# A change to a kernel

A Trainium2 kernel in raw Bass. Each change is traced through the code before it is run; then its result is given, and at the end why.

## The inputs

The reference program's inputs, by name, type and shape:

~~~text
x: float32 [4, 512, 512]
ctx_1024: float32 [4, 512, 256]
L0_attn_w_qkv: float32 [512, 1536]
L0_attn_w_o: float32 [512, 512]
L0_xattn_in_proj_w: float32 [512, 256]
L0_xattn_conv_w: float32 [512, 4]
L0_xattn_conv_b: float32 [512]
L0_xattn_x_proj_w: float32 [48, 512]
L0_xattn_dt_proj_w: float32 [512, 16]
L0_xattn_dt_proj_b: float32 [512]
L0_xattn_A_log: float32 [512, 16]
L0_xattn_D: float32 [512]
L0_ffn_w_fc: float32 [2048, 512]
L0_ffn_w_proj: float32 [512, 2048]
~~~

## The kernel

This version passes the check below. Parts that the changes do not touch are left out, as marked.

~~~python
from contextlib import ExitStack
import concourse.bass as bass
from concourse import mybir
F32 = mybir.dt.float32
F32R = mybir.dt.float32r
BF16 = mybir.dt.bfloat16
ALU = mybir.AluOpType
ACT = mybir.ActivationFunctionType
AX = mybir.AxisListType
P = 128
B, L, DM = 4, 512, 512
NH, HD = 16, 32
HALF = HD // 2
DC, DS, DR, TAPS = 256, 16, 16, 4
FF = 4 * DM
LT = L // P
ET = DM // P
KD = DM // P
KC = DC // P
FT = FF // P
EPS = 1e-5
EPS_Q = 1e-6
Q_B = 128.0
MASKED = -1e30
SLOTS = B * 8
CH = 256
STATES = B * DS
ENTRIES = DS + 1
HB_RING, BC_RING = 4, 4
XF = 8
P_AT = [0, 512, 1024, 896]
Q_AT = [0, 128, 384, 768]
P_W = 1280
STEP = 12
BATCH = DS * STEP
AHEAD = 12
SWITCH = 4
PATIENCE = 0.3
WEIGHT = {'pe': {'ln1b': 0,
# ... lines 40 to 119 left out
STATE = {'exp': [-3, 3], 'dbu': [-19.1, -14.1], 'scan': [0, 6], 'ht': [7.6, 8.8, 10, 11.2]}
SKIP = {'skip': [-9, -3.2], 'ht': [0.4, 1.4, 2.4, 3.4]}
ATTN = {'stack': [-11.6],
# ... lines 123 to 126 left out
QUOTIENT = {'on': [18], 'ot': [20]}
FRONT = [{'xload': [-187.4, -187, -184, -181.2],
# ... lines 129 to 142 left out
SSM_FRONT = [{'cload': [-199],
# ... lines 144 to 160 left out
ATTN_END = {'resid': [1.5], 'wo': [4, 6, 8, 10], 'ln2a': [15], 'ln2b': [18]}
SSM_END = {'gate': [23, 25.5, 28, 30.5],
# ... lines 163 to 165 left out
WEIGHTS = [{'fwload': [460.5, 482, 482.1, 482.3],
# ... lines 167 to 170 left out
TILE = {'fxload': [-32.6],
# ... lines 172 to 183 left out
FIRST_TILE = {'xa': [-13], 'xb': [-9.8], 'xc': [-6.8]}
PACE = {'slot': 18, 'ffn': 601.9, 'tile': 15, 'tail': 834, 'tail_step': 12, 'tail_load': -20}
def schedule():
    out = []
    def add(start, times, name=lambda kind, n: (kind, n)):
        for kind, at in times.items():
            out.extend((start + t, (kind, *name(kind, n))) for n, t in enumerate(at))
# ... lines 191 to 221 left out
W_KINDS = ("rot", "v", "wo")
W_ITEMS = [item for _, item in sorted(((t, x) for t, x in schedule() if x[0] in W_KINDS), key=lambda x: x[0])]
def chunk_uses():
    holds, number, last = [], {}, {}
    for item in W_ITEMS:
        kind, *a = item
        key = (kind, a[0], a[1])
        if key not in number:
            number[key] = len(holds)
            holds.append(a[1] + {"rot": 0, "v": 4, "wo": 6}[kind])
        last[number[key]] = item
    return holds, number, last
CHUNK, CHUNK_OF, LAST_USER = chunk_uses()
PARTS = ((0, 1, 2, 3), (2, 3, 0, 1))
T_NEEDS = [3, 3, 5, 5, 5]
EMPTIED_BY = {"ln1b": "act", "inproj": "act", "xproj": "act", "ct": "act", "dt": "act", "v": "act", "pv": "act",
              "ot": "act", "on": "dve", "rot": "dve", "wo": "dve"}
def y_reader(item):
    return "act" if item[0] == "ht" and item[1] % ENTRIES == 0 else "dve"
# ... lines 241 to 441 left out
TABLES = {"exp": "exp", "e": "exp", "dt": "exp", "silu": "silu", "gate": "silu", "fc": "gelu"}
# ... lines 443 to 448 left out
    before, ring = {}, {}
# ... lines 450 to 534 left out
ORDER = plan()
ORDER["pe"] = [x for item in ORDER["pe"] for x in ((("first", item), item) if item[0] in W_KINDS else (item,))]
def check_order():
    for items in ORDER.values():
        at = {item: n for n, item in enumerate(items)}
        for kind in {item[0] for item in items}:
            mine = [item for item in items if item[0] == kind]
            assert kind == "first" or mine == sorted(mine), kind
        if items is ORDER["pe"]:
            for p in range(SLOTS):
                assert at["s", p, 4] < at["t", p, 0] and (p == 0 or at["t", p - 1, 4] < at["s", p, 0])
            for g in range(SLOTS // 2):
                assert at["pv", 2 * g + 1] < at["on", g] < at["ot", g]
check_order()
TASK = {item: n for n, item in enumerate(x for x in ORDER["pe"] if x[0] in EMPTIED_BY)}
FREED = {}
# ... lines 551 to 553 left out
Y_ITEMS = [x for x in ORDER["pe"] if x[0] in ("ht", "gt", "wtot")]
Y_TURN = {item: n for n, item in enumerate(Y_ITEMS)}
Y_FREED = {}
# ... lines 557 to 559 left out
TURNS = [x for x in ORDER["pe"] if x[0] in ("xt", "ht_ffn")]
assert all([x for x in ORDER[e] if x[0] in ("xt", "ht_ffn")] == TURNS for e in ("act", "dve"))
TURN = {item: n for n, item in enumerate(TURNS)}
TR_BANK = [n % 2 if x[1] >= AHEAD else 0 for n, x in enumerate(TURNS)]
TR_BEFORE = [max((m for m in range(n) if TR_BANK[m] == bank), default=None) for n, bank in enumerate(TR_BANK)]
DOWN_BANK = [t % 2 if t >= AHEAD else 0 for t in range(B * LT)]
DOWN_BEFORE = [max((m for m in range(t) if DOWN_BANK[m] == bank), default=None) for t, bank in enumerate(DOWN_BANK)]
SCRATCH = [x[:3] for x in ORDER["pe"] if x[0] == "dt" or (x[0] == "rot" and x[3] == 0)]
def layer_kernel(nc, t_in, out):
    sems = {}
    with ExitStack() as ctx:
        base = [(nc.sbuf_base + 31) // 32 * 32]
        def sb(name, shape, dt=F32):
            size = 4 if dt in (F32, F32R) else 2
            n = size
            for d in shape[1:]:
                n *= d
            at = base[0]
            base[0] += (n + 31) // 32 * 32
            assert base[0] <= nc.sbuf_usable_end, (name, base[0], nc.sbuf_usable_end)
            return nc.alloc_sbuf_tensor_at(name, shape, dt, offset=at)
        def sem(name):
            sems[name] = ctx.enter_context(nc.semaphore(name))
            return sems[name]
        ident = sb("ident", [P, P])
        ones = sb("ones", [P, P])
        neg_half = sb("neg_half", [P, 4])
        phase_base = base[0]
        ident_r = sb("ident_r", [P, P], F32R)
# ... lines 589 to 636 left out
        x_pad = sb("x_pad", [P, 520])
        tmp = sb("tmp", [P, 4, L])
        hl = sb("hl", [P, 4, L], F32R)
        late = base[0]
# ... lines 641 to 685 left out
        ps = ctx.enter_context(nc.psum_tensor("ps", [P, 8, 512], F32))
        M = [ps[:, 0, :], ps[:, 1, :]]
        R = [ps[:, 2, :], ps[:, 3, :]]
        da = ps[:, 4:6, :]
        Y = [ps[:, 6, :], ps[:, 7, :]]
        UP = [ps[:, 2, :], ps[:, 3, :]]
        TR = [ps[:, 0, :], ps[:, 4, :]]
        DOWN = [ps[:, 1, :], ps[:, 5, :]]
        qk_d = nc.dram_tensor("qk_d", [B, 2, NH, 4, HALF, L], F32, kind="Internal").ap()
        bc_d = nc.dram_tensor("bc_d", [B, DS, L], F32, kind="Internal").ap()
        x2_d = nc.dram_tensor("x2_d", [B, LT, P, DM], F32, kind="Internal").ap()
# ... lines 697 to 705 left out
        x2_stored = [sem(f"x2_stored{i}") for i in range(LT)]
        pool_set = sem("pool_set")
        a_exp = sem("a_exp")
        a_ready = sem("a_ready")
# ... lines 710 to 739 left out
        act_own = sem("act_own")
        dve_own = sem("dve_own")
        fw_in = [[sem(f"fw_in{w}{c}") for c in range(4)] for w in range(2)]
        wsum_ready = sem("wsum_ready")
        tern_done = sem("tern_done")
        xf_in = [sem(f"xf_in{i}") for i in range(XF)]
        fx_var = sem("fx_var")
        fx_pow = sem("fx_pow")
        xq_done = sem("xq_done")
        tr_full = sem("tr_full")
        tr_hi = sem("tr_hi")
        tr_free = sem("tr_free")
        fc_full = sem("fc_full")
        gelu_done = sem("gelu_done")
        fh_var = sem("fh_var")
        fh_pow = sem("fh_pow")
        fh_nmr = sem("fh_nmr")
        hn_done = sem("hn_done")
        hq_done = sem("hq_done")
        proj_full = sem("proj_full")
        y_ready = sem("y_ready")
        y_stored = [sem("y_stored0"), sem("y_stored1")]
        CONSTS = {
            "basic": [(ident, t_in["ident"]), (small, t_in["small"])],
            "inproj": [(in_w, t_in["in_w"])],
            "rotary": [(cos, t_in["cos"]), (sin, t_in["sin"])],
            "scan": [(xp_w, t_in["xp_w"]), (dt_w, t_in["dt_w"])],
        }
        def consts(eng, *groups):
            for group in groups:
                eng.wait_ge(const_in[group], 16 * len(CONSTS[group]))
        def piece(j):
            i, h = divmod(j, 2)
            b, n = divmod(i, DS)
            return b, n, h, 2 * (ENTRIES * b + 1 + n) + h
        def y_filled(eng, item):
            eng.wait_ge(y_full, Y_TURN[item] + 1)
        def y_taken(eng, item):
            who, count = Y_FREED[item]
            eng.wait_ge(y_free[who], count)
        def y_bank(item):
            return Y[Y_TURN[item] % 2]
        def hb_free(eng, e):
            if e >= HB_RING:
                y_filled(eng, ("ht", (e - HB_RING) // 2, LT - 1))
        def delta_over(eng, b):
            eng.wait_ge(da_ready, 2 * DS * (b + 1))
        def attention_over(eng):
            emptied(eng, TASK["wo", B - 1, 1, 1])
            emptied(eng, TASK["pv", SLOTS - 1])
            emptied(eng, TASK["ot", SLOTS // 2 - 1])
        def freed(eng, n):
            if n >= 2:
                who, count = FREED[n - 2]
                eng.wait_ge(m_free[who], count)
        def emptied(eng, n):
            who, count = FREED[n]
            eng.wait_ge(m_free[who], count)
        def scratch_free(eng, item):
            n = SCRATCH.index(item)
            if n:
                kind = SCRATCH[n - 1][0]
                eng.wait_ge(lo_ready if kind == "rot" else delta_ready, sum(x[0] == kind for x in SCRATCH[:n]))
        def ring_free(r):
            if r >= 2:
                p, n = divmod(r - 2, 10)
                if n < 5:
                    nc.tensor.wait_ge(e_done, 5 * p + n + 1)
                else:
                    nc.tensor.wait_ge(p_ready, 5 * p + n - 4)
        def x2(t):
            return xf[:, t % XF, :] if t < AHEAD else xr[B - 1][:, t % LT, :]
        class Own:
            def __init__(self, eng, s):
                self.eng, self.s, self.n = eng, s, 0
            def done(self, ins):
                ins.then_inc(self.s, 1)
                self.n += 1
            def settle(self):
                self.eng.wait_ge(self.s, self.n)
        S_UNITS = [[(0, 3, 0)], [(0, 2, 0), (0, 0, 384)], [(0, 1, 0), (1, 1, 256)], [(1, 3, 0)],
                   [(1, 2, 0), (1, 0, 384)]]
        T_UNITS = [[(0, 0, 0)], [(0, 1, 0), (0, 3, 384)], [(1, 0, 0)], [(1, 1, 0), (1, 3, 384)],
                   [(0, 2, 0), (1, 2, 256)]]
        block = ctx.enter_context(nc.Block())
        @block.sync
        def _(sp):
            def load_chunk(c):
                sp.dma_start(w_ring[:, c % 2], t_in["w_attn"][CHUNK[c]]).then_inc(w_in[c % 2], 16)
            def load_consts(group):
                for dst, src in CONSTS[group]:
                    sp.dma_start(dst[:], src).then_inc(const_in[group], 16)
            for item in ORDER["sp"]:
                kind, *a = item
                if kind == "xload":
                    b, t = a
                    i = LT * b + t
                    if i >= 2:
                        sp.wait_ge(m_full, TASK["ln1b", (i - 2) // LT, (i - 2) % LT] + 1)
                    sp.dma_start(x_in[:, i % 2], t_in["x"][b, t]).then_inc(x_in_s[i % 2], 16)
                    if i == 1:
                        load_consts("basic")
                elif kind == "wload":
                    c, = a
                    if c >= 2:
                        sp.wait_ge(m_full, TASK[LAST_USER[c - 2]] + 1)
                    load_chunk(c)
                    if c < 2:
                        load_consts(("rotary", "scan")[c])
                elif kind == "cload":
                    b, = a
                    if b:
                        sp.wait_ge(m_full, TASK["inproj", b - 1, ET - 1] + 1)
                    sp.dma_start(ctx_in[:], t_in["ctx"][b]).then_inc(ctx_in_s, 16)
                    if b == 0:
                        load_consts("inproj")
                elif kind == "lo":
                    b, n = a
                    sp.wait_ge(lo_ready, 4 * b + n + 1)
                    for part in range(4):
                        heads = qk_d[b, n % 2, 8 * (n // 2):8 * (n // 2) + 8, part]
                        sp.dma_start(heads, hl[:, part, :].bitcast(F32)).then_inc(hl_stored, 16)
                elif kind == "xproj":
                    b, = a
                    emptied(sp, TASK["xproj", b])
                    sp.dma_start(bc_d[b], x_dbl[DR:DR + DS, :]).then_inc(bc_stored, 16)
                elif kind == "bcload":
                    i, = a
                    b, n = divmod(i, DS)
                    sp.wait_ge(bc_stored, 16 * (b + 1))
                    if i >= BC_RING:
                        sp.wait_ge(dbu_ready, 2 * (i - BC_RING + 1))
                    sp.dma_start(b_bc[:, i % BC_RING, :], bc_d[b, n, :].partition_broadcast(P))\
                        .then_inc(bc_in[i % BC_RING], 16)
                elif kind == "stack":
                    p, = a
                    b, sb_ = divmod(p, 8)
                    sp.wait_ge(hl_stored, 64 * (4 * b + 2 * (sb_ // 4) + 2))
                    if p >= 2:
                        sp.wait_ge(s_full, 5 * (p - 1))
                    for h in range(2):
                        head = 2 * sb_ + h
                        q = qk_d[b, 0, head].rearrange("s p n -> (s p) n")
                        k = qk_d[b, 1, head].rearrange("s p n -> (s p) n")
                        for dst, rows, src in ((q_st, (0, 64), q), (q_st, (64, 128), q), (k_st, (0, 64), k),
                                               (k_st, (64, 96), k[32:64]), (k_st, (96, 128), k[0:32])):
                            sp.dma_start(dst[rows[0]:rows[1], p % 2, h, :].bitcast(F32), src).then_inc(stack_in[p % 2], 16)
                elif kind == "resid":
                    b, = a
                    if b and b < B - 1:
                        for n in range(LT):
                            sp.wait_ge(x2_stored[n], 16 * b)
                    if b == B - 1:
                        sp.wait_ge(skip_ready, 2 * B)
                        sp.wait_ge(du_ready, ET * B)
                        sp.wait_ge(m_full, TASK["xproj", B - 1] + 1)
                    sp.dma_start(xr[b][:], t_in["x"][b].rearrange("t p n -> p t n")).then_inc(resid_in, 16)
                elif kind == "x2store":
                    b, t = a
                    sp.wait_ge(xadd_done, LT * b + t + 1)
                    sp.dma_start(x2_d[b, t], xr[b][:, t, :]).then_inc(x2_stored[t], 16)
                elif kind == "fwload":
                    w, n = a
                    c = PARTS[w][n]
                    if w == 0 and n == 0:
                        sp.wait_ge(m_full, TASK["v", B - 1, 1, 1] + 1)
                        sp.wait_ge(lo_ready, 4 * B)
                        sp.wait_ge(delta_ready, ET * B)
                        sp.wait_ge(hl_stored, 64 * 4 * B)
                        sp.wait_ge(conv_done, 3 * ET * B)
                    elif w and c >= 2:
                        sp.wait_ge(s_full, 5 * SLOTS)
                    elif w:
                        sp.wait_ge((da_ready, dbu_ready)[c], 2 * DS * (B - 1))
                    sp.dma_start(raw[w][:, c, :], t_in[("w_fc", "w_pr")[w]][:, FF * c:FF * c + FF])\
                        .then_inc(fw_in[w][c], 16)
                elif kind == "fxload":
                    t, = a
                    sp.wait_ge(x2_stored[t % LT], 16 * (t // LT + 1))
                    if t >= XF:
                        sp.wait_ge(y_ready, t - XF + 1)
                    else:
                        sp.wait_ge(m_full, TASK["pv", SLOTS - 1] + 1)
                    sp.dma_start(xf[:, t % XF, :], x2_d[t // LT, t % LT]).then_inc(xf_in[t % XF], 16)
                elif kind == "proj":
                    t, = a
                    sp.wait_ge(y_ready, t + 1)
                    sp.dma_start(out[t // LT, t % LT], y_out[:, t % 2, :]).then_inc(y_stored[t % 2], 16)
            for n in range(2):
                sp.wait_ge(y_stored[n], 16 * B * LT // 2)
        @block.gpsimd
        def _(pool):
            for ap, value in ((ones[:], 1.0), (neg_half[:], -0.5), (x_pad[:, 0:TAPS - 1], 0.0)):
                nc.gpsimd.memset(ap, value).then_inc(pool_set, 1)
            zeros = xn_t[:, 0, 0:P]
            nc.gpsimd.memset(zeros, 0.0).then_inc(pool_set, 1)
            pool.wait_ge(pool_set, 4)
            for ap, keep, fill, step in ((ident_r, ALU.not_equal, 1.0, -1), (mask_qk, ALU.is_ge, MASKED, -1)):
                nc.gpsimd.affine_select(out=ap[:], in_=zeros, compare_op=keep, fill=fill, base=0,
                                        pattern=[[step, P]], channel_multiplier=-step).then_inc(pool_set, 1)
            for kind, *a in ORDER["pool"]:
                if kind == "dbu":
                    j, = a
                    b, n, h, e = piece(j)
                    i = DS * b + n
                    pool.wait_ge(du_ready, ET * (b + 1))
                    pool.wait_ge(bc_in[i % BC_RING], 16 * (i // BC_RING + 1))
                    hb_free(pool, e)
                    nc.gpsimd.tensor_tensor(hb[:, e % HB_RING], du[b % 2][:, 2 * h:2 * h + 2, :],
                                            b_bc[:, i % BC_RING, :].unsqueeze(1).to_broadcast([P, 2, L]),
                                            ALU.mult).then_inc(dbu_ready, 1)
                elif kind == "du":
                    b, et = a
                    i = ET * b + et
                    pool.wait_ge(delta_ready, i + 1)
                    pool.wait_ge(u_ready, i + 1)
                    if b >= 2:
                        pool.wait_ge(dbu_ready, 2 * DS * (b - 1))
                    nc.gpsimd.tensor_tensor(du[b % 2][:, et, :], delta[b % 2][:, et, :], u[:, et, :], ALU.mult)\
                        .then_inc(du_ready, 1)
                elif kind == "rot":
                    b, n, _ = a
                    emptied(pool, TASK[(kind, *a)])
                    nc.gpsimd.tensor_tensor(tmp[:, 0, :], tmp[:, 0, :], tmp[:, 3, :], ALU.subtract)
                    nc.gpsimd.tensor_tensor(tmp[:, 1, :], tmp[:, 1, :], tmp[:, 2, :], ALU.add).then_inc(rot_done, 1)
                elif kind == "lo":
                    b, n = a
                    pool.wait_ge(hi_ready, 4 * b + n + 1)
                    nc.gpsimd.tensor_tensor(hl[:, 2:4, :], tmp[:, 0:2, :], hl[:, 0:2, :].bitcast(F32), ALU.subtract)\
                        .then_inc(lo_ready, 1)
                elif kind == "xadd":
                    b, t = a
                    pool.wait_ge(gate_ready, ET * (b + 1))
                    y_taken(pool, ("gt", b, ET - 1))
                    nc.gpsimd.tensor_tensor(xr[b][:, t, :], xr[b][:, t, :], y_acc[:, b % 2, t, :], ALU.add)\
                        .then_inc(xadd_done, 1)
                elif kind == "ln1a":
                    b, t = a
                    i = LT * b + t
                    pool.wait_ge(ln1_var, i + 1)
                    nc.gpsimd.tensor_tensor(rstd[:, i % 2], mv[:, i % 2, 1:2], neg_half[:, 0:1], ALU.pow)\
                        .then_inc(ln1_rstd, 1)
                elif kind == "ln2a":
                    b, = a
                    pool.wait_ge(ln2_var, b + 1)
                    nc.gpsimd.tensor_tensor(rstd2[:, b % 2], ve2[:], neg_half[:], ALU.pow).then_inc(ln2_rstd, 1)
                elif kind in ("xa", "xb"):
                    t, = a
                    n = (kind == "xb")
                    pool.wait_ge(fx_var, 2 * t + n + 1)
                    nc.gpsimd.tensor_tensor(fx[:, t % 4, 2 + n:3 + n], fx[:, t % 4, 4 + n:5 + n],
                                            neg_half[:, 0:1], ALU.pow).then_inc(fx_pow, 1)
                elif kind == "hstat":
                    t, = a
                    pool.wait_ge(fh_var, t + 1)
                    nc.gpsimd.tensor_tensor(fh[:, t % 4, 2:3], fh[:, t % 4, 4:5], neg_half[:, 0:1], ALU.pow)\
                        .then_inc(fh_pow, 1)
        @block.scalar
        def _(act):
            own = Own(act, act_own)
            consts(act, "basic")
            nc.scalar.preload_act_table_set("natural_log_exp_and_others")
            nc.scalar.activation(a_neg[:], a_log, ACT.Exp).then_inc(a_exp, 1)
            tables = "exp"
            act.wait_ge(pool_set, 6)
            for kind, *a in ORDER["act"]:
                if TABLES.get(kind, tables) == "exp" != tables:
                    nc.scalar.preload_act_table_set("natural_log_exp_and_others")
                    tables = "exp"
                elif kind in TABLES:
                    tables = TABLES[kind]
                if kind == "exp":
                    j, = a
                    b, n, h, e = piece(j)
                    act.wait_ge(a_ready, 1)
                    act.wait_ge(delta_ready, ET * b + 2 * h + 2)
                    if j:
                        act.wait_ge(scan_done, j)
                    else:
                        act.wait_ge(da_zero, 1)
                    for m in range(2):
                        et = 2 * h + m
                        ins = nc.scalar.activation(da[:, m, 1:L], delta[b % 2][:, et, 1:L], ACT.Exp,
                                                   scale=a_neg[:, et, n:n + 1])
                    ins.then_inc(da_ready, 1)
                elif kind == "skip":
                    b, h = a
                    e = 2 * ENTRIES * b + h
                    act.wait_ge(u_ready, ET * b + 2 * h + 2)
                    hb_free(act, e)
                    for m in range(2):
                        et = 2 * h + m
                        ins = nc.scalar.activation(hb[:, e % HB_RING, m, :], u[:, et, :], ACT.Copy,
                                                   scale=d_skip[:, et, :])
                    ins.then_inc(skip_ready, 1)
                elif kind == "ht":
                    r, tb = a
                    b, k = divmod(r, ENTRIES)
                    if k:
                        continue
                    y_filled(act, (kind, r, tb))
                    if b >= 2:
                        act.wait_ge(xadd_done, LT * (b - 1))
                    nc.scalar.activation(y_acc[:, b % 2, tb, :], y_bank((kind, r, tb)), ACT.Copy).then_inc(y_free["act"], 1)
                elif kind == "ln1b":
                    b, t = a
                    n = TASK[kind, b, t]
                    act.wait_ge(m_full, n + 1)
                    if b and t == 0:
                        act.wait_ge(m_full, TASK["v", b - 1, 1, 1] + 1)
                    nc.scalar.activation(xn_t[:, :, P * t:P * t + P], M[n % 2].rearrange("p (d k) -> p d k", d=KD),
                                         ACT.Copy).then_inc(m_free["act"], 1)
                elif kind == "inproj":
                    b, et = a
                    n = TASK[kind, b, et]
                    i = ET * b + et
                    act.wait_ge(m_full, n + 1)
                    if i:
                        act.wait_ge(conv_done, 3 * i)
                    if b:
                        act.wait_ge(skip_ready, 2 * b)
                        act.wait_ge(m_full, TASK["xproj", b - 1] + 1)
                        act.wait_ge(du_ready, ET * (b - 1) + et + 1)
                    nc.scalar.activation(u[:, et, :], M[n % 2], ACT.Identity, bias=conv_b[:, et, :],
                                         scale=conv_w[:, et, TAPS - 1:TAPS])
                    nc.scalar.activation(x_pad[:, TAPS - 1:TAPS - 1 + L], M[n % 2], ACT.Copy)\
                        .then_inc(m_free["act"], 1)
                elif kind == "silu":
                    b, et = a
                    act.wait_ge(conv_done, 3 * (ET * b + et + 1))
                    nc.scalar.activation(u[:, et, :], u[:, et, :], ACT.Silu).then_inc(u_ready, 1)
                elif kind == "xproj":
                    b, = a
                    n = TASK[kind, b]
                    act.wait_ge(m_full, n + 1)
                    if b:
                        act.wait_ge(bc_stored, 16 * b)
                        act.wait_ge(m_full, max(TASK["dt", b - 1, ET - 1], TASK["ct", b - 1]) + 1)
                    nc.scalar.activation(x_dbl[:], M[n % 2][0:DR + 2 * DS, :], ACT.Copy).then_inc(m_free["act"], 1)
                elif kind == "ct":
                    b, = a
                    n = TASK[kind, b]
                    act.wait_ge(m_full, n + 1)
                    if b >= 2:
                        y_taken(act, ("ht", ENTRIES * (b - 1) - 1, LT - 1))
                    nc.scalar.activation(ct[:, b % 2], M[n % 2][:, 0:LT * DS].rearrange("p (t n) -> p t n", t=LT),
                                         ACT.Copy).then_inc(m_free["act"], 1)
                elif kind == "dt":
                    b, et = a
                    n = TASK[kind, b, et]
                    act.wait_ge(m_full, n + 1)
                    scratch_free(act, ("dt", b, et))
                    nc.scalar.activation(tmp[:, 0, :], M[n % 2], ACT.Identity, bias=dt_b[:, et, :])\
                        .then_inc(m_free["act"], 1)
                    act.wait_ge(m_free["act"], FREED[n][1])
                    own.done(nc.scalar.activation(tmp[:, 1, :], tmp[:, 0, :], ACT.Abs))
                    own.settle()
                    own.done(nc.scalar.activation(tmp[:, 1, :], tmp[:, 1, :], ACT.Exp, scale=-1.0))
                    own.settle()
                    nc.scalar.activation(tmp[:, 2, :], tmp[:, 1, :], ACT.Ln, bias=1.0).then_inc(sp_ready, 1)
                elif kind == "hi":
                    b, n = a
                    i = 4 * b + n
                    act.wait_ge(rot_done, i + 1)
                    if i:
                        act.wait_ge(hl_stored, 64 * i)
                    nc.scalar.activation(hl[:, 0:2, :], tmp[:, 0:2, :], ACT.Copy).then_inc(hi_ready, 1)
                elif kind == "v":
                    b, c, tt = a
                    n = TASK[kind, b, c, tt]
                    act.wait_ge(m_full, n + 1)
                    if b:
                        act.wait_ge(m_full, TASK["pv", 8 * (b - 1) + 4 * c + 3] + 1)
                    nc.scalar.activation(v_sb[:, 2 * tt:2 * tt + 2, CH * c:CH * c + CH],
                                         M[n % 2].rearrange("p (t n) -> p t n", t=2), ACT.Copy)\
                        .then_inc(m_free["act"], 1)
                elif kind == "e":
                    p, n = a
                    b, sb_ = divmod(p, 8)
                    bank = R[(10 * p + n) % 2]
                    act.wait_ge(max_done, 5 * p + n + 1)
                    for h, i, col in S_UNITS[n]:
                        w = P * (i + 1)
                        ins = nc.scalar.activation(p_q[:, h, Q_AT[i]:Q_AT[i] + w], bank[:, col:col + w], ACT.Exp,
                                                   bias=m_col[:, i, h:h + 1],
                                                   accum_out=z_sum[:, b % 2, sb_ // 2, i, 2 * (sb_ % 2) + h:2 * (sb_ % 2) + h + 1])
                    ins.then_inc(e_done, 1)
                elif kind == "t":
                    p, n = a
                    bank = R[(10 * p + 5 + n) % 2]
                    act.wait_ge(t_full, 5 * p + n + 1)
                    if p:
                        act.wait_ge(m_full, TASK["pv", p - 1] + 1)
                    if n < 4:
                        dst = p_t[:, n // 2, 512 * (n % 2):512 * (n % 2) + 512]
                        src = bank
                    else:
                        dst = p_t[:, :, P_AT[2]:P_AT[2] + 256]
                        src = bank.rearrange("p (h n) -> p h n", h=2)
                    nc.scalar.activation(dst, src, ACT.Copy).then_inc(p_ready, 1)
                elif kind == "pv":
# ... lines 1141 to 1203 left out
        def _(pe):
            consts(pe, "basic")
            pe.wait_ge(pool_set, 6)
            def chunk_in(c):
                pe.wait_ge(w_in[c % 2], 16 * (c // 2 + 1))
            for kind, *a in ORDER["pe"]:
# ... lines 1210 to 1375 left out
                elif kind == "wtot":
# ... lines 1377 to 1379 left out
                    y_taken(pe, Y_ITEMS[q - 2])
                    nc.tensor.matmul(Y[q % 2][:, 0:4], ones[:], w_sum[:, w, :], start=True, stop=True)\
                        .then_inc(y_full, 1)
                elif kind in ("xt", "ht_ffn"):
# ... lines 1384 to 1429 left out
        def _(dve):
            own = Own(dve, dve_own)
            v = nc.vector
            dve.wait_ge(pool_set, 6)
            v.memset(da[:, :, 0:1], 0.0).then_inc(da_zero, 1)
            def scales(f, w):
                own.done(v.reciprocal(f[:, 9:10], f[:, 8:9]))
                own.done(v.tensor_scalar(f[:, 12:13], f[:, 8:9], gam_q[:, w:w + 1], None, ALU.mult))
                own.settle()
                own.done(v.tensor_scalar(f[:, 10:11], f[:, 9:10], Q_B, None, ALU.mult))
                own.settle()
            for kind, *a in ORDER["dve"]:
                if kind == "scan":
# ... lines 1443 to 1446 left out
                    h = hb[:, e % HB_RING].rearrange("p a n -> p (a n)")
                    v.tensor_tensor_scan(h, da.rearrange("p a n -> p (a n)"), h, 0.0, ALU.mult, ALU.add)\
                        .then_inc(scan_done, 1)
                elif kind == "ht":
# ... lines 1451 to 1460 left out
                    v.scalar_tensor_tensor(out=y, in0=y_bank((kind, r, tb)), scalar=ct[:, b % 2, tb, n:n + 1], in1=y,
                                           op0=ALU.mult, op1=ALU.add).then_inc(y_free["dve"], 1)
                elif kind == "ln1a":
                    b, t = a
# ... lines 1465 to 1472 left out
                elif kind == "ln1b":
# ... lines 1474 to 1476 left out
                    v.tensor_scalar(x_in[:, i % 2, :], x_in[:, i % 2, :], mv[:, i % 2, 0:1], rstd[:, i % 2],
                                    ALU.subtract, ALU.mult).then_inc(ln1_done, 1)
                elif kind == "inproj":
                    b, et = a
                    if b == 0 and et == 0:
                        consts(dve, "basic")
                        dve.wait_ge(a_exp, 1)
                        v.tensor_scalar(a_neg[:], a_neg[:], -1.0, None, ALU.mult).then_inc(a_ready, 1)
                    i = ET * b + et
                    emptied(dve, TASK[kind, b, et])
                    for tap in range(TAPS - 1):
                        if tap:
                            dve.wait_ge(conv_done, 3 * i + tap)
                        v.scalar_tensor_tensor(out=u[:, et, :], in0=x_pad[:, tap:tap + L],
                                               scalar=conv_w[:, et, tap:tap + 1], in1=u[:, et, :],
                                               op0=ALU.mult, op1=ALU.add).then_inc(conv_done, 1)
                elif kind == "delta":
                    b, et = a
# ... lines 1495 to 1499 left out
                    d = delta[b % 2][:, et, :]
                    own.done(v.tensor_scalar(d, tmp[:, 1, :], 1.0, 1.0, ALU.add, ALU.subtract))
                    own.settle()
                    own.done(v.tensor_tensor(d, tmp[:, 1, :], d, ALU.subtract))
                    own.settle()
                    own.done(v.tensor_tensor(d, d, tmp[:, 2, :], ALU.add))
                    own.settle()
                    v.scalar_tensor_tensor(out=d, in0=tmp[:, 0, :], scalar=0.0, in1=d, op0=ALU.max, op1=ALU.add)\
                        .then_inc(delta_ready, 1)
                elif kind == "rot" and a[2] == 0:
# ... lines 1510 to 1514 left out
                    dve.wait_ge(m_full, task + 1)
                    own.done(v.tensor_tensor(tmp[:, 0, :], bank, cos[:], ALU.mult))
                    v.tensor_tensor(tmp[:, 2, :], bank, sin[:], ALU.mult).then_inc(m_free["dve"], 1)
                elif kind == "rot":
                    b, n, _ = a
                    task = TASK[(kind, *a)]
                    bank = M[task % 2]
                    dve.wait_ge(m_full, task + 1)
                    v.tensor_tensor(tmp[:, 3, :], bank, sin[:], ALU.mult)
                    v.tensor_tensor(tmp[:, 1, :], bank, cos[:], ALU.mult).then_inc(m_free["dve"], 1)
                elif kind == "s":
                    p, n = a
# ... lines 1527 to 1536 left out
                elif kind == "on":
# ... lines 1538 to 1545 left out
                    v.tensor_tensor(o_n[:, g % 2].rearrange("p t (h c) -> p t h c", h=4),
                                    M[n % 2].rearrange("p (t h c) -> p t h c", t=LT, h=4),
                                    z.unsqueeze(3).to_broadcast([P, LT, 4, HD]), ALU.mult).then_inc(m_free["dve"], 1)
                elif kind == "wo":
                    b, c, tt = a
# ... lines 1551 to 1566 left out
                elif kind == "ln2b":
                    b, = a
                    dve.wait_ge(ln2_rstd, b + 1)
                    v.scalar_tensor_tensor(out=nmr2[:, b % 2], in0=mv2[:, :, 0], scalar=-1.0, in1=rstd2[:, b % 2],
                                           op0=ALU.mult, op1=ALU.mult).then_inc(ln2_ready, 1)
                elif kind == "gt":
                    b, et = a
                    y_taken(dve, ("ht", ENTRIES * (b + 1) - 1, LT - 1))
                    y_filled(dve, (kind, b, et))
                    dst = y_acc[:, b % 2, :, P * et:P * et + P]
                    v.tensor_tensor(dst, y_bank((kind, b, et)).rearrange("p (t n) -> p t n", t=LT), dst, ALU.mult)\
                        .then_inc(y_free["dve"], 1)
                elif kind == "wtot":
# ... lines 1580 to 1583 left out
                    y_taken(dve, (kind, w))
                    own.done(v.tensor_scalar(g, g, 1.0 / (DM * FF), None, ALU.mult))
                    own.settle()
                    own.done(v.tensor_scalar(thr[:, w:w + 1], g, EPS_Q, 0.5, ALU.add, ALU.mult))
                    own.done(v.tensor_scalar(nthr[:, w:w + 1], g, EPS_Q, -0.5, ALU.add, ALU.mult))
                    own.done(v.tensor_scalar(gam_q[:, w:w + 1], g, 1.0 / Q_B, None, ALU.mult))
                    own.settle()
                elif kind == "tern":
# ... lines 1592 to 1598 left out
                    v.scalar_tensor_tensor(out=dst, in0=raw[w][:, c, :], scalar=thr[:, w:w + 1], in1=low[:],
                                           op0=ALU.is_gt, op1=ALU.subtract).then_inc(tern_done, 1)
                elif kind == "xa":
                    t, = a
# ... lines 1603 to 1613 left out
                elif kind == "xb":
                    t, = a
                    f = fx[:, t % 4]
                    dve.wait_ge(fx_pow, 2 * t + 1)
                    own.done(v.tensor_scalar(f[:, 6:7], f[:, 1:2], f[:, 2:3], f[:, 2:3], ALU.mult, ALU.mult))
                    own.settle()
                    v.tensor_scalar(f[:, 5:6], f[:, 6:7], EPS_Q, None, ALU.add).then_inc(fx_var, 1)
                elif kind == "xc":
                    t, = a
                    f, x = fx[:, t % 4], xq[:, t % 2, :]
                    dve.wait_ge(fx_pow, 2 * t + 2)
                    own.done(v.tensor_scalar(f[:, 7:8], f[:, 2:3], f[:, 3:4], None, ALU.mult))
                    own.settle()
                    if t >= 2:
                        dve.wait_ge(tr_full, TURN["xt", t - 2] + 1)
                    else:
                        attention_over(dve)
                    own.done(v.tensor_scalar(x, x2(t), f[:, 0:1], f[:, 7:8], ALU.subtract, ALU.mult))
                    own.settle()
                    own.done(v.tensor_reduce(f[:, 8:9], x, AX.X, ALU.max, apply_absolute_value=True))
                    own.settle()
                    scales(f, 0)
                    v.tensor_scalar(x, x, f[:, 10:11], Q_B, ALU.mult, ALU.min).then_inc(xq_done, 1)
                elif kind in ("xt", "ht_ffn"):
                    t = a[0]
# ... lines 1639 to 1652 left out
                    v.scalar_tensor_tensor(out=dst, in0=TR[TR_BANK[tr]].rearrange("p (k n) -> p k n", n=P), scalar=-Q_B,
                                           in1=hi.bitcast(F32), op0=ALU.max, op1=ALU.subtract).then_inc(tr_free, 1)
                elif kind == "fc":
                    t, n = a
# ... lines 1657 to 1665 left out
                elif kind == "hnmr":
                    t, = a
                    f = fh[:, t % 4]
                    dve.wait_ge(fh_pow, t + 1)
                    v.tensor_scalar(f[:, 3:4], f[:, 0:1], f[:, 2:3], -1.0, ALU.mult, ALU.mult).then_inc(fh_nmr, 1)
                elif kind == "hn":
                    t, h = a
# ... lines 1673 to 1682 left out
                elif kind == "hq":
                    t, h = a
                    half = h_sb[:, t % 2, FF // 2 * h:FF // 2 * (h + 1)]
                    v.tensor_scalar(half, half, fh[:, t % 4, 10:11], Q_B, ALU.mult, ALU.min).then_inc(hq_done, 1)
                elif kind == "proj":
                    t, = a
# ... lines 1689 to 1691 left out
                    v.scalar_tensor_tensor(out=y_out[:, t % 2, :], in0=DOWN[DOWN_BANK[t]], scalar=fh[:, t % 4, 12:13],
                                           in1=x2(t), op0=ALU.mult, op1=ALU.add).then_inc(y_ready, 1)
def constants():
    import numpy as np
    pos = np.arange(L, dtype=np.float32)
    inv = (1.0 / np.float32(10000.0) ** (np.arange(0, HD, 2, dtype=np.float32) / np.float32(HD))).astype(np.float32)
    angle = np.tile((inv[:, None] * pos[None, :]).astype(np.float32), (P // HALF, 1))
    root = float(HD) ** -0.25
    return {
        "cos": (root * np.cos(angle)).astype(np.float32), "sin": (root * np.sin(angle)).astype(np.float32),
        "ident": np.eye(P, dtype=np.float32),
    }
def kernel(**inputs):
# ... lines 1705 to 1708 left out
    def rows(w):
        return w.reshape(w.shape[0] // P, P, w.shape[1]).transpose(1, 0, 2)
# ... lines 1711 to 1720 left out
    def cols(m):
        return m.reshape(ET, P, -1).transpose(1, 0, 2)
# ... lines 1723 to 1738 left out
    t_in = {k[3:]: nc.dram_tensor(k, v.shape, mybir.dt.from_np(v.dtype), kind="ExternalInput").ap()
            for k, v in arrays.items()}
    out = nc.dram_tensor("out_y", (B, LT, P, DM), F32, kind="ExternalOutput").ap()
# ... lines 1742 to 1745 left out
~~~

## The check

Each version is built for the chip and then run in the instruction-level simulator with its race detector on. The run must end, and the outputs must be finite and agree with the reference within bounds. A version can fail by a data race, a semaphore race, a deadlock, NaN or inf, wrong values, a read of memory that it has not written, or a refusal by the build. The simulator fills memory that was never written with NaN and refuses most reads of bytes that still belong to an earlier tile.

## Change 1, to the kernel above

~~~diff
--- before.py
+++ after.py
@@ -937,6 +937,8 @@
             for ap, keep, fill, step in ((ident_r, ALU.not_equal, 1.0, -1), (mask_qk, ALU.is_ge, MASKED, -1)):
                 nc.gpsimd.affine_select(out=ap[:], in_=zeros, compare_op=keep, fill=fill, base=0,
                                         pattern=[[step, P]], channel_multiplier=-step).then_inc(pool_set, 1)
+            pool.wait_ge(pool_set, 6)
+            nc.gpsimd.tensor_copy(tmp[:, 1, :], tmp[:, 0, :])
             for kind, *a in ORDER["pool"]:
                 if kind == "dbu":
                     j, = a
~~~

### Trace

1. The diff has one hunk, in the `gpsimd` block, after the two `affine_select` instructions and before the `ORDER["pool"]` loop. It adds `pool.wait_ge(pool_set, 6)` and `nc.gpsimd.tensor_copy(tmp[:, 1, :], tmp[:, 0, :])`. Touched: semaphore `pool_set`, and SBUF buffer `tmp` (`[P, 4, L]`, F32), slices 0 (read) and 1 (written). The copy carries no `then_inc`.

2. The wait. `pool_set` is incremented by three memsets (`ones`, `neg_half`, `x_pad`), then the `zeros` memset, giving 4, then by two `affine_select`s, giving 6. All come from this queue, before the wait. Other engines already wait for 6: `act.wait_ge(pool_set, 6)`, `pe.wait_ge(pool_set, 6)`, `dve.wait_ge(pool_set, 6)`. Can it hang? No: all six increments precede it and the selects wait on nothing after 4. No decrement or clear is printed. The wait closes.

3. Legality of the copy. Source and destination are SBUF, F32, `[128, 512]` each, slices of one tensor at element offsets 0 and 512. GpSimd may run `tensor_copy` on SBUF; PSUM is not involved. No new allocation. Closes.

4. Who writes `tmp[:, 0, :]` before the copy reads it? The printed writers are: Act `dt`, `nc.scalar.activation(tmp[:, 0, :], M[n % 2], ...)`; DVE `rot`, `own.done(v.tensor_tensor(tmp[:, 0, :], bank, cos[:], ALU.mult))`; Pool `rot`, a subtraction in place. The first `SCRATCH` item is either a `dt` or a `rot` with index 0. Both need a matmul result: `act.wait_ge(m_full, n + 1)` or `dve.wait_ge(m_full, task + 1)`. Pool's startup code initialises `ones`, `neg_half`, `x_pad`, `zeros` (in `xn_t`), `ident_r` and `mask_qk`; none is `tmp`.

5. Could `tmp` share bytes with something already written? `sb` is a bump allocator, `base[0]` advancing per tensor, and `x_pad`, `tmp`, `hl` follow in sequence. `late = base[0]` comes after `hl`, and `phase_base` comes earlier, so a later overlay may start at one of these addresses (lines 641 to 685 are left out). FFN buffers such as `raw` overlay the phase: `fwload` with `w == 0 and n == 0` waits `lo_ready` at `4 * B` and `delta_ready` at `ET * B`, which fits memory shared with `tmp`. Those loads come only after the last `lo` and `delta` of batch `B - 1`. So an overlay supplies no bytes at the start either.

6. Can the copy happen late enough for a first write of slice 0 to precede it? Its only wait is on `pool_set`, which Pool's own short startup meets. PE starts its loop only after `consts(pe, "basic")` and `pe.wait_ge(pool_set, 6)`, so every matmul follows the same count of 6 that releases the copy. After that count the first `dt` or `rot` still needs `ln1b` transposes, their evacuation by Act, and projection matmuls, together with DMA loads of `x`, constants and weights. `ln1b` on DVE also needs `rstd`, which comes from Pool's `ln1a` (`nc.gpsimd.tensor_tensor(rstd[:, i % 2], mv[...], neg_half[:, 0:1], ALU.pow)`). That instruction is in `ORDER["pool"]`, queued behind the copy. `v.tensor_scalar(x_in[:, i % 2, :], ..., rstd[:, i % 2], ...)` feeds the PE `ln1b` task and `xn_t`, from which the projections come. So slice 0 cannot be written before the copy is issued, and the first write lies a long chain after it. The copy reads memory no instruction has written.

7. Is it a race as well? The copy has no increment, and the next Pool readers and writers of `tmp` are `rot`, after `emptied(pool, TASK[(kind, *a)])`. The first writer of slice 1 elsewhere is Act `dt` (`ACT.Abs` into `tmp[:, 1, :]`) or DVE `rot` second half; the first writer of slice 0 is the same item. Neither waits on a semaphore that the copy itself increments. However, those writers do follow `ln1_rstd`, which a later Pool instruction increments. The Trainium skill's GPSIMD page says consecutive Pool instructions are not a barrier between Q7 cores: each core starts the next as soon as its own share is done. A later instruction with all 128 partitions needs every core's share, and each core reaches it after its share of the copy, so on these facts `ln1_rstd` orders the copy's work loosely; whether the race detector credits that is not settled. In either case, this conflict needs the later write to exist; the unwritten read occurs first, at the copy itself.

8. Do NaNs reach an output? The destination slice 1 is overwritten whole before use: `dt` writes it with `Abs` before `Exp`, and `rot` writes it with `tensor_tensor(tmp[:, 1, :], bank, cos[:], ALU.mult)` before Pool's add. So values downstream would be unaffected; the fault is the read itself, which the check names separately from NaN in outputs.

9. Weighing. The wait is harmless and the instruction legal. The read of `tmp[:, 0, :]` precedes every possible write on every schedule, because `ln1a` sits behind it on the same queue. That is certain and met first; a race on `tmp` is only possible and later. The forecast is a read of memory never written.

Verdict before the run: it reads memory that it has not written, or goes out of bounds (chance of passing: 4 in 100).

### Result

The version read memory that it had not written, or went out of bounds.

~~~text
RuntimeError: Attempt to read data for sbuf tensor tmp_92 (id: 49) accessed memory that's uninitialized
~~~

## Trying a fix

Step 6 found it: the message's sbuf tensor `tmp_92` (id 49) is `tmp`, read as slice 0 by the added `tensor_copy` before any write. Slice 0 needs an initial value and a wait ahead of the copy; the copy itself should be counted before PE starts, because step 7 left that order open.

~~~diff
--- before.py
+++ after.py
@@ -939,5 +939,7 @@
                                         pattern=[[step, P]], channel_multiplier=-step).then_inc(pool_set, 1)
             pool.wait_ge(pool_set, 6)
-            nc.gpsimd.tensor_copy(tmp[:, 1, :], tmp[:, 0, :])
+            nc.gpsimd.memset(tmp[:, 0, :], 0.0).then_inc(pool_set, 1)
+            pool.wait_ge(pool_set, 7)
+            nc.gpsimd.tensor_copy(tmp[:, 1, :], tmp[:, 0, :]).then_inc(pool_set, 1)
             for kind, *a in ORDER["pool"]:
                 if kind == "dbu":
@@ -1206,5 +1208,5 @@
         def _(pe):
             consts(pe, "basic")
-            pe.wait_ge(pool_set, 6)
+            pe.wait_ge(pool_set, 8)
             def chunk_in(c):
                 pe.wait_ge(w_in[c % 2], 16 * (c // 2 + 1))
~~~

The memset writes all 512 columns the copy reads, and the wait for 7 orders them. Increments 7 and 8 follow Pool's wait for 6, so the other engines' waits for 6 stay safe. PE waits for 8, and each first writer of `tmp` needs a matmul through `m_full`. Pool's startup waits on no other engine, so no cycle forms, and no memory is added. The remaining risk lies in lines left out. Chance of passing: 94 in 100.

The patched version passed the check.

The run confirms that the patched version passes, though not on a chip; no run tested the wait for 8 alone. The patch cures the fault: the copy stays whole, and its source is written and waited for. The copy now moves zeros, which `dt` or `rot` overwrite before use, so the patch is not meant to change any output. PE's wait for 8 also orders the copy before the first `dt` or `rot`, but it gives up the overlap of PE's first tasks, which need not touch `tmp`, with Pool's memset and copy.

## Why change 1 failed

The deciding rule comes from the check: a `tensor_copy` that reads SBUF memory the version has not written is refused. Before the change, nothing read `tmp` during startup; in the main loop the readers whose waits are printed wait for the items that fill it, while the waits of `delta` are left out.

On a chip likely only the checker objects (not run): `dt` and `rot` overwrite all of `tmp[:, 1, :]` before it is used, so stale bytes copied there reach no result.

The trace in hindsight. The forecast was right. Steps 4 and 6 decided it: no startup writer of `tmp`, and a copy released by `pool_set` at 6.

Step 6 argues too widely with "`xn_t`, from which the projections come". The `cload` branch waits on `TASK["inproj", b - 1, ET - 1]` before it reloads `ctx_in`, so `inproj` likely reads `ctx_in`, and the route to `dt` need not pass `ln1a`. The same guess carries step 7's "those writers do follow `ln1_rstd`" and step 9's "because `ln1a` sits behind it". The PE lines and the plan that would settle it are left out. The finding stands on the count of 6 and the matmul chain, and the message bears it out. Without `ln1a` on the route to `dt`, those two make the early read a matter of time and not of a proven order, so step 6's "cannot be written before the copy is issued" and step 9's "on every schedule" and "That is certain" claim more than the printed lines show.

Step 7's possible race stays unsettled for the failing version: the patched version counts the copy and makes PE wait for it, so its pass does not show whether the older order would have been enough. Step 7's "the first writer of slice 0 is the same item" holds for `dt` only: on DVE the `rot` item with `a[2] == 0` writes slice 0, and the other `rot` item writes slice 1. Nothing in the verdict rests on it.

To carry over. When an instruction is added to an engine's startup, list who has written each operand that it reads by the time it can run. A wait that covers the setup memsets says nothing about scratch that only the main loop fills.
